# A change to a kernel

A Trainium2 kernel in raw Bass. Each change is traced through the code before it is run; then its result is given, and at the end why.

## The inputs

From the reference program:

~~~python
kernel_name = 'mk_flamingo_gated_d1_seqx_r4_68bb3c'
~~~

The reference program's inputs, by name, type and shape:

~~~text
x: float32 [16, 112, 512]
ctx_512: float32 [16, 375, 128]
g_xattn: float32 [1]
g_ffn: float32 [1]
L0_xattn_Wq: float32 [2048, 512]
L0_xattn_w_kc_q: float32 [16, 128, 384]
L0_xattn_w_kc_kv: float32 [16, 128, 128]
L0_xattn_W_qr: float32 [16, 384, 64]
L0_xattn_W_kr: float32 [16, 128, 64]
L0_xattn_Wo: float32 [512, 2048]
L0_ffn_gate_w: float32 [64, 512]
L0_ffn_gu_w: float32 [64, 256, 512]
L0_ffn_dp_w: float32 [64, 512, 128]
L0_ffn_sh_gate_w: float32 [128, 512]
L0_ffn_sh_up_w: float32 [128, 512]
L0_ffn_sh_down_w: float32 [512, 128]
L0_ffn_sh_gate1_w: float32 [1, 512]
~~~

## The kernel

This version passes the check below. Parts that the changes do not touch are left out, as marked.

~~~python
from contextlib import ExitStack
import numpy as np
import concourse.bass as bass
from concourse import mybir
F32 = mybir.dt.float32
F32R = mybir.dt.float32r
I32 = mybir.dt.int32
U32 = mybir.dt.uint32
ALU = mybir.AluOpType
ACT = mybir.ActivationFunctionType
AX_X = mybir.AxisListType.X
B, S, C = 16, 112, 512
L, D = 375, 128
H, K, Q, R = 16, 128, 384, 64
E, I, TOP = 64, 128, 8
EPS = 1e-5
P = 128
CJ = C // P
# ... lines 19 to 23 left out
GB = 4
# ... lines 25 to 31 left out
TILES = [(rows, n) for places, rows, n in KINDS for _ in range(places)]
CAPS = [rows * n for rows, n in TILES]
# ... lines 34 to 38 left out
ID_AT, W_AT, TO_AT, RW = C, C + 2 * TOP, C + 3 * TOP, C + 4 * TOP
# ... lines 40 to 46 left out
def shape_constants():
# ... lines 48 to 56 left out
    return {
        "c_cos_q": qt(cq), "c_sin_q": qt(sr), "c_cos_k": lt(ck), "c_sin_k": lt(skn),
        "c_ident": np.eye(P, dtype=np.float32),
# ... lines 60 to 62 left out
        "c_minus_half": np.full((P, 1), -0.5, np.float32),
# ... lines 64 to 93 left out
NROWS = 3
# ... lines 95 to 98 left out
NF, NO, NX, NW, NV, NP = 3, 4, 8, 2, 4, 4
# ... lines 100 to 177 left out
def x_bank(b):
    return 4 + b if b < GB else 7
# ... lines 180 to 196 left out
def build(nc, a, out):
    with ExitStack() as ctx:
# ... lines 199 to 202 left out
        bank = [ctx.enter_context(nc.psum_tensor(f"bank{i}", [P, 512], F32)) for i in range(8)]
# ... lines 204 to 206 left out
        v_dram = nc.dram_tensor("v_dram", [H, 2, D, C], F32).ap()
        xn2_dram = nc.dram_tensor("xn2_dram", [B * S, C], F32).ap()
        slot_rows = nc.dram_tensor("slot_rows", [E * SPAN, RW], F32).ap()
        parts = nc.dram_tensor("parts", [SPARE + YR, C], F32).ap()
        base = nc.dram_tensor("base", [B * S, C], F32).ap()
# ... lines 212 to 215 left out
        ident = kept("ident", [P, P])
        before = kept("before", [S, S])
# ... lines 218 to 234 left out
        minus_half = kept("minus_half", [P, 1])
# ... lines 236 to 239 left out
        shared_out = kept("shared_out", [I, C])
# ... lines 241 to 247 left out
        with ExitStack() as late_ctx:
            v_late = [[late_ctx.enter_context(nc.sbuf_tensor(f"v_late{h}{p}", [D, C], F32R)) for p in "hl"]
                      for h in V_LATE_WEIGHTS]
        with ExitStack() as fill_ctx:
            blank = fill_ctx.enter_context(nc.sbuf_tensor("blank", [TR, RW], F32))
            early_rows = [fill_ctx.enter_context(nc.sbuf_tensor(f"early_rows{i}", [S, RW], F32)) for i in range(2)]
# ... lines 254 to 259 left out
        v_w = [[sb(f"v_w{i}{p}", [D, C], F32R) for p in "hl"] for i in range(2)]
        with ExitStack() as wo_ctx:
            wo = [wo_ctx.enter_context(nc.sbuf_tensor(f"wo{i}", [K, C], F32)) for i in range(NO)]
        v_w += [[sb(f"v_w{i}{p}", [D, C], F32R) for p in "hl"] for i in range(2, NV)]
        with ExitStack() as late_ctx:
            v_late += [[late_ctx.enter_context(nc.sbuf_tensor(f"v_late{h}{p}", [D, C], F32R)) for p in "hl"]
                       for h in V_LATE_TOKENS]
        xn_t = [sb(f"xn_t{p}", [P, CJ, GB, S], F32R) for p in "hl"]
        x_sb = [sb(f"x_sb{i}", [S, C]) for i in range(NX)]
# ... lines 269 to 275 left out
        row_inv = sb("row_inv", [P, NP])
        xn1 = [sb(f"xn1{i}", [S, C]) for i in range(2)]
        rows = [sb(f"rows{i}", [S, RW]) for i in range(NROWS)] + early_rows
        xn2_t = sb("xn2_t", [P, CJ, S])
        ln_stats = [sb(f"ln_stats{i}", [S, 16]) for i in range(GB + 1)]
        left = sb("left", [S, E])
        mask = sb("mask", [S, E])
        rank_sb = sb("rank_sb", [S, E])
        scratch_e = sb("scratch_e", [S, TOP, E])
        top = sb("top", [S, TOP])
        top_i = sb("top_i", [S, TOP], U32)
        raised = sb("raised", [S, TOP])
        place = sb("place", [S, TOP])
        pos_i = [sb(f"pos_i{i}", [S, TOP], I32) for i in range(NROWS + 2)]
        small = sb("small", [S, 8])
        with ExitStack() as turn_ctx:
            def turn_sb(name, shape, dt=F32):
                return turn_ctx.enter_context(nc.sbuf_tensor(name, shape, dt))
            q_hk = [[turn_sb(f"q_hk{i}{p}", [K, GT], F32R) for p in "hl"] for i in range(2)]
            q_rope = [turn_sb(f"q_rope{i}", [QW, QC, GT]) for i in range(2)]
            q_sin = turn_sb("q_sin", [QW, QC, GT])
            w_m = [turn_sb(f"w_m{i}", [R, Q + D]) for i in range(NF)]
# ... lines 298 to 303 stand in the diff
        with ExitStack() as expert_ctx:
            def expert_sb(name, shape, dt=F32):
                return expert_ctx.enter_context(nc.sbuf_tensor(name, shape, dt))
            w_ex = [expert_sb(f"w_ex{i}", [P, CJ * 2 * I + C]) for i in range(NE)]
            w_gu = [w[:, 0:CJ * 2 * I].rearrange("p (j i) -> p j i", j=CJ) for w in w_ex]
            w_dp = [w[:, CJ * 2 * I:] for w in w_ex]
            w_gu_s = [[expert_sb(f"w_gu_s{i}{p}", [P, CJ, 2 * I], F32R) for p in "hl"] for i in range(2)]
            w_dp_s = [[expert_sb(f"w_dp_s{i}{p}", [I, C], F32R) for p in "hl"] for i in range(3)]
            xg_t = [[expert_sb(f"xg_t{i}{p}", [P, CJ * CAP], F32R) for p in "hl"] for i in range(2)]
            e_tanh = [expert_sb(f"e_tanh{i}", [I, CAP]) for i in range(2)]
            e_half = [expert_sb(f"e_half{i}", [I, CAP]) for i in range(2)]
            e_inner = [expert_sb(f"e_inner{i}", [I, CAP]) for i in range(2)]
            e_inner_s = [[expert_sb(f"e_inner_s{i}{p}", [I, CAP], F32R) for p in "hl"] for i in range(2)]
        p_in = [kept(f"p_in{i}", [P, KY, C]) for i in range(NC)]
        p_sum = [kept(f"p_sum{i}", [P, C]) for i in range(NC)]
        l_xt = kept("l_xt", [P, CJ, TR])
        sh_t = [kept(f"sh_t{i}", [P, I]) for i in range(2)]
        sh_v = [kept(f"sh_v{i}", [P, I]) for i in range(2)]
        x_g = [kept(f"x_g{i}", [P, 3, RW]) for i in range(3)]
        xs_t = [kept(f"xs_t{i}", [P, CJ, P]) for i in range(2)]
        y_sb = [[kept(f"y_sb{i}{t}", [P, C]) for t in range(3)] for i in range(NY)]
        late_tiles = [[kept(f"{n}{i}", [P, C]) for n in ("xs_late", "base_late")] for i in range(EARLY_TILES, CT)]
# ... lines 326 to 331 left out
        early_base = [kept(f"base_early{i}", [P, C]) for i in range(EARLY_TILES)]
# ... lines 333 to 337 left out
        early_xs = [kept(f"xs_early{i}", [P, C]) for i in range(EARLY_TILES)]
# ... lines 339 to 342 left out
        s_first, s_const, s_late, s_zero = sem("s_first"), sem("s_const"), sem("s_late"), sem("s_zero")
        s_const_k = sem("s_const_k")
        s_tanh, s_pad = sem("s_tanh"), sem("s_pad")
        s_wm_ld = [sem(f"s_wm_ld{i}") for i in range(NF)]
        s_m, s_m_copy, s_m_st = sem("s_m"), sem("s_m_copy"), [sem(f"s_m_st{i}") for i in range(NW)]
# ... lines 348 to 350 left out
        s_x = [sem(f"s_x{i}") for i in range(NX)]
# ... lines 352 to 357 left out
        s_bn1, s_rs1, s_nm1 = sem("s_bn1"), sem("s_rs1"), sem("s_nm1")
# ... lines 359 to 388 left out
        lp = {n: sem(f"s_loop_{n}") for n in ("load", "found", "own", "next", "to", "rows", "turn", "turned",
# ... lines 390 to 393 left out
        s_p_out, p_out_from = s_x[:NC], 16 * B // NX
# ... lines 395 to 400 left out
                eng.wait_ge(s_base_st[i], 16 * GB * (NG // 2))
        def wait_rows_put(eng):
            for x in range(E - NY, E):
                eng.wait_ge(s_put[x % NY], 16 * rows_put(x))
        def take(eng, name, value=1):
            eng.wait_ge(lp[name], value)
            eng.sem_clear(lp[name])
        def behind_loop(eng, body):
            eng.wait_ge(s_rounds, 10)
            n = eng.value_load(rounds[0:1, 0:1], min_val=0, max_val=-(-(B * S - min(CAPS)) // TR))
            with eng.If(n > 0):
                wait_rows_put(eng)
                with eng.Fori(0, n) as r:
                    with eng.Fori(0, E) as x:
                        body(eng, r, x)
        def load_slots(eng, x):
            e = eng.value_load(order[0:1, x:x + 1], min_val=0, max_val=E - 1)
            size, n = TILES[x]
            if x >= NXE:
                eng.wait_ge(s_et, FIRST[x - NXE + 1])
                eng.wait_ge(s_own, 3 * (x - NXE) + 1)
            eng.dma_start(x_g[x % NXE][0:size, 0:n, :], slot_rows.rearrange("(e m) w -> e m w", m=SPAN)
# ... lines 423 to 430 stand in the diff
                sp.dma_start(x_sb[b % NX][:], a["x"][b * S:(b + 1) * S, :]).then_inc(s_x[b % NX], 16)
            def load_wq(n):
                if n < H:
                    if n >= NW:
                        sp.wait_ge(s_wq_lo, n - NW + 1)
                    sp.dma_start(wq[n % NW][:], a["w_q"][n]).then_inc(s_wq_ld[n % NW], 16)
            def load_wcq(n):
                if n < H:
                    if n >= NW:
                        sp.wait_ge(s_wcq_lo, n - NW + 1)
                    sp.dma_start(wcq[n % NW][:], a["w_cq"][n]).then_inc(s_wcq_ld[n % NW], 16)
            def store_wq(n):
                if n < H:
                    sp.wait_ge(s_wq_hi, n + 1)
                    sp.wait_ge(s_wq_lo, n + 1)
                    for p in range(2):
                        sp.dma_start(wq_dram[n, p], wq_s[n % 2][p][:].bitcast(F32)).then_inc(s_wq_st[n % 2], 16)
            def store_wcq(n):
                if n < H:
                    sp.wait_ge(s_wcq_hi, n + 1)
                    sp.wait_ge(s_wcq_lo, n + 1)
                    for p in range(2):
# ... lines 453 to 469 left out
            def load_wm(h):
                if h < H:
                    if h >= NF:
                        sp.wait_ge(s_m, h - NF + 1)
                    sp.dma_start(w_m[h % NF][:], a["w_m"][h]).then_inc(s_wm_ld[h % NF], 16)
            def store_m(h):
                sp.wait_ge(s_m_copy, h + 1)
# ... lines 477 to 511 left out
                    sp.wait_ge(s_xn2_st[row_buffer(b)], 16)
                for h in V_LATE:
                    for p in range(2):
                        sp.dma_start(v_late[h - V_LATE[0]][p][:].bitcast(F32), v_dram[h, p]).then_inc(s_v_late, 16)
            def load_context(b):
                if b:
                    sp.wait_ge(s_krope, 6 * (b - 1) + 3)
                sp.dma_start(kv_raw[:], a["ctx"][b].rearrange("(j p) d -> p j d", p=LP)).then_inc(s_kv, 16)
            def load_base(i):
                for dst, src in ((xs, xn2_dram), (base_in, base)):
                    sp.dma_start(dst[i][:], src[i * P:(i + 1) * P, :]).then_inc(s_base_in, 16)
            def load_early():
                sp.wait_ge(s_o, NG * H)
                for i in range(NROWS + 2):
                    sp.wait_ge(s_xn2_st[i], 16 * max(row_uses(b) for b in range(EARLY_BATCHES) if row_buffer(b) == i))
                sp.wait_ge(s_base_st[0], 16 * 2 * GB)
                sp.wait_ge(s_base_st[1], 16 * GB)
                sp.dma_start(spare[:], a["c_spare"]).then_inc(s_spare, 16)
                for i in range(EARLY_TILES):
                    load_base(i)
            def finish(step, b):
                if step == "norm":
                    sp.wait_ge(s_nm2, b + 1)
# ... lines 535 to 545 stand in the diff
            load_wcq(1)
            for h in range(1, NF):
                load_wm(h)
            load_wq(NW)
            load_context(0)
            sp.dma_start(cos_k[:], a["c_cos_k"]).then_inc(s_const_k, 16)
            sp.dma_start(sin_k[:], a["c_sin_k"]).then_inc(s_const_k, 16)
            def load_late():
                sp.dma_start(gates[:, 0:1], a["g_xattn"].partition_broadcast(P)).then_inc(s_late, 16)
                sp.dma_start(gates[:, 1:2], a["g_ffn"].partition_broadcast(P)).then_inc(s_late, 16)
                for dst, src in ((before, "c_before"), (ones, "c_ones"), (expert, "c_expert"),
                                 (expert_entries, "c_expert_entries"), (own_row, "c_own_row"), (lower_first, "c_lower_first"),
                                 (lower_own, "c_lower_own"), (number, "c_number"), (caps, "c_caps"),
                                 (token_w, "token_w"), (shared_out, "shared_out")):
                    sp.dma_start(dst[:], a[src]).then_inc(s_late, 16)
            def fill_slots(n, tile):
                if n == 0:
                    sp.wait_ge(s_blank, 1)
                sp.wait_ge(s_score, tile)
                sp.dma_start(slot_rows[n * SPAN:n * SPAN + CAP, :].rearrange("(p t) w -> p t w", t=CAP // TR),
                             blank[:].unsqueeze(1).to_broadcast([TR, CAP // TR, RW])).then_inc(s_zero, 16)
            def passes(p):
                for h in range(H if p >= NG - 1 else H - NV):
                    load_v(p * H + h + NV)
            for g in range(NG):
                for h in range(H + 2):
                    if h < H:
# ... lines 573 to 583 left out
                        if g == 0:
                            if h:
                                store_m(h - 1)
                            load_wm(h + NF)
# ... lines 588 to 591 left out
                    if h == (H if g else X_AT):
                        for b in range((g + 1) * GB, min((g + 2) * GB, B)):
                            load_x(b)
# ... lines 595 to 659 left out
                take(eng, "stored")
            behind_loop(sp, body)
            wait_rows_put(sp)
            def load_parts(i):
                if i >= NC:
                    sp.wait_ge(s_p_pair, QC * NQ + i - NC + 1)
                sp.dma_start(p_in[i % NC][:], parts[SPARE + i * P * KY:SPARE + (i + 1) * P * KY, :].rearrange("(p k) c -> p k c", k=KY))\
                    .then_inc(s_p_in[i % NC], 16)
            for i in range(NC):
                load_parts(i)
            for i in range(CT):
                if i + NC < CT:
                    load_parts(i + NC)
                sp.wait_ge(s_p_sum, B + i + 1)
                sp.dma_start(out[i * P:(i + 1) * P, :], p_sum[i % NC][:]).then_inc(s_p_out[i % NC], 16)
            for i in range(NC):
                sp.wait_ge(s_p_out[i], p_out_from + 16 * len(range(i, CT, NC)))
        def tensor(pe):
            def products(out_ap, weights, moving, first, last):
                (wh, wl), (mh, ml) = weights, moving
                pe.matmul(out_ap, wh, mh, start=first, stop=False)
                pe.matmul(out_ap, wh, ml, start=False, stop=False)
# ... lines 682 to 687 stand in the diff
                        pe.wait_ge(s_v_lo, H)
# ... lines 689 to 695 stand in the diff
                pe.wait_ge(s_krope, 6 * b + 4)
                if b == 0:
                    pe.wait_ge(s_v_lo, CONTEXT_AT - FOLD_AT)
                if b == 1:
                    pe.wait_ge(s_v_lo, H)
                if b + GB - 1 < B:
                    pe.wait_ge(s_xlow, b + GB)
                elif b == B - GB + 1:
                    pe.wait_ge(s_route, NR * (B - GB - LEFT[NG - 2]))
                else:
                    pe.wait_ge(s_kt_lo, b)
                for j in range(LJ):
                    m = pe.transpose(bank[7][:, j * LP:(j + 1) * LP], kv_full[:, j, :], ident[0:LP, 0:LP])
                m.then_inc(s_kt, 1)
            def project(g, h):
                n = g * H + h
                if g:
                    pe.wait_ge(s_wq_ld[n % 2], 16 * H // 2 + 32 * ((n - H) // 2 + 1))
                else:
                    pe.wait_ge(s_wq_hi, n + 1)
                    pe.wait_ge(s_wq_lo, n + 1)
                if h:
# ... lines 718 to 745 left out
            def fold_m(h):
                pe.wait_ge(s_wm_ld[h % NF], 16 * (h // NF + 1))
                if h:
                    pe.wait_ge(s_m_copy, h)
                for c in range(QC):
                    m = pe.matmul(bank[6][0:QW, c * D:(c + 1) * D], w_m[h % NF][:, c * QW:(c + 1) * QW],
                                  w_m[h % NF][:, Q:Q + D], start=True, stop=True)
                m.then_inc(s_m, 1)
# ... lines 754 to 760 left out
            def to_context(g, h):
# ... lines 762 to 764 left out
                else:
                    pe.wait_ge(s_m_copy, h + 1)
# ... lines 767 to 786 left out
            def turn_tile(b, t):
# ... lines 788 to 796 left out
                for j in range(LJ):
                    m = pe.transpose(bank[bk][0:LP, j * P:(j + 1) * P], prob[n % NP][:, j * LP:(j + 1) * LP], ident[:])
# ... lines 799 to 851 left out
            def finish(step, b):
                turned, logits, ranks = route_banks(b)
                if step == "turn":
# ... lines 855 to 866 left out
                    for j in range(CJ):
                        m = pe.transpose(bank[turned][:, j * S:(j + 1) * S], rows[row_buffer(b)][:, j * P:(j + 1) * P],
                                         ident[0:S, 0:S])
                    m.then_inc(s_x2tr, 1)
                if step == "router":
                    pe.wait_ge(s_x2t, b + 1)
                    if b in left_over(b // GB) and b < B - GB - LEFT[NG - 2]:
                        pe.wait_ge(s_ctx_lo, NBK * (b // GB + 2) * GB)
                    if 0 < b < B - GB and b not in left_over(b // GB):
                        pe.wait_ge(s_route, NR * (b - 1) + R_MASK)
                    if b in left_over(NG - 2):
                        pe.wait_ge(s_kt_lo, B)
                    for j in range(CJ):
                        m = pe.matmul(bank[logits][0:S, 0:E], xn2_t[:, j, :], token_w[:, j, 0:E],
                                      start=(j == 0), stop=(j == CJ - 1))
                    m.then_inc(s_token, 1)
                if step == "rank":
                    if b == held(NG)[0]:
                        pe.wait_ge(s_pt_lo, RT * B)
                    pe.wait_ge(s_route, NR * b + R_MASK)
                    pe.matmul(bank[ranks][0:S, 0:E], before[:], mask[:], start=True, stop=False)
                    pe.matmul(bank[ranks][0:S, 0:E], ones[:, 0:S], count[:], start=False, stop=True).then_inc(s_rank, 1)
                if step == "order":
                    pe.wait_ge(s_route, NR * b + R_COUNT)
                    pe.matmul(bank[6][0:E, 0:P], count[:], ones[:], start=True, stop=True)
                    pe.matmul(bank[6][0:E, P:P + E], ones[:, 0:E], count[:], start=True, stop=True).then_inc(s_total, 1)
# ... lines 893 to 898 stand in the diff
            for g in range(NG):
# ... lines 900 to 906 stand in the diff
                    if g == 0 and h == CONTEXT_AT:
                        turn_context(0)
                    for step, b in between(g, 2 * h):
                        finish(step, b)
                    for t in {H: (0,), H + 1: (1, 2)}.get(h, ()):
                        score_tile(g, g * GB, t)
                    if h >= 2:
                        to_context(g, h - 2)
                    if g == 0 and h >= FOLD_AT:
                        fold_v(h - FOLD_AT)
                    for step, b in between(g, 2 * h + 1):
                        finish(step, b)
                if g == 0:
                    pe.wait_ge(s_late, LATE_LOADED)
                for t in range(GB * RT + ALL_LAGS):
                    if EARLY_SCORES <= t < GB * RT:
                        score_tile(g, g * GB + t // RT, t % RT)
                    if g == NG - 1 and t == HALF:
                        for h in range(H):
                            out_head(NG - 1, h, "all")
                    if g == NG - 1 and LATE.get(t):
                        finish(*LATE.get(t))
# ... lines 929 to 938 left out
                    if t < GB * RT:
                        b, i = g * GB + t // RT, t % RT
                        if i == 7 and b + GB < B:
                            turn_x(b + GB)
# ... lines 943 to 952 left out
            def turn(x):
                size, tiles = TILES[x]
                pe.wait_ge(s_xg[x % NXE], 16 * (x // NXE + 1))
                for t in range(tiles):
# ... lines 957 to 959 left out
                    for j in range(CJ):
                        m = pe.transpose(bank[n % 3][:, j * size:(j + 1) * size], x_g[x % NXE][0:size, t, j * P:(j + 1) * P],
                                         ident[0:size, 0:size])
# ... lines 963 to 990 left out
            def body(eng, r, x):
                take(eng, "rows")
                for j in range(CJ):
                    m = eng.transpose(bank[0][:, j * TR:(j + 1) * TR], x_g[0][0:TR, 0, j * P:(j + 1) * P], ident[0:TR, 0:TR])
# ... lines 995 to 1005 left out
            def turn_base(i):
# ... lines 1007 to 1010 left out
                for j in range(CJ):
                    m = pe.transpose(bank[i % 2][:, j * P:(j + 1) * P], xs[i][:, j * P:(j + 1) * P], ident[:])
# ... lines 1013 to 1021 left out
            def shared_turn(i):
# ... lines 1023 to 1025 left out
                pe.transpose(bank[4][:, 0:P], sh_w[i % 2][:], ident[:]).then_inc(s_sh_tr, 1)
            def shared_down(i):
                pe.wait_ge(s_sh_wt, NQ + i + 1)
                if i >= 3:
                    pe.wait_ge(s_p_sum, B + i - 2)
                pe.matmul(bank[5 + i % 3][:], sh_wt[i % 2][:], shared_out[:], start=True, stop=False)
                pe.matmul(bank[5 + i % 3][:], ident[:], base_in[i][:], start=False, stop=True).then_inc(s_sh_out, 1)
            for i in range(CT + 2):
                if i < CT:
                    turn_base(i)
                if 1 <= i <= CT:
                    shared_in(i - 1)
                if i >= 2:
                    shared_turn(i - 2)
                    shared_down(i - 2)
        def vector(dve):
            def stats_x(b):
                dve.wait_ge(s_x[b % NX], 16 * (b // NX + 1))
                if b > GB:
                    dve.wait_ge(s_nm1, b)
                st = ln_stats[min(b, GB)]
                dve.bn_stats(st[:, 0:6], x_sb[b % NX][:]).then_inc(s_bn1, 1)
                dve.wait_ge(s_bn1, 2 * b + 1)
# ... lines 1049 to 1058 stand in the diff
                dve.tensor_tensor(xn_t[1][:, :, b % GB, :],
                                  bank[x_bank(b)][:, 0:CJ * S].rearrange("p (j s) -> p j s", j=CJ), xn_t[0][:, :, b % GB, :], ALU.subtract).then_inc(s_xlow, 1)
            def turn_context(b):
                high, low = kv_t[b % 2]
                dve.wait_ge(s_kt_hi, b + 1)
                dve.tensor_tensor(low[:, 0:L], bank[7][:, 0:L], high[:, 0:L], ALU.subtract).then_inc(s_kt_lo, 1)
            def project(n):
                high, low = q_hk[n % 2]
                dve.wait_ge(s_hk_hi, n + 1)
                dve.tensor_tensor(low[:], bank[0][:, 0:GT], high[:], ALU.subtract).then_inc(s_hk_lo, 1)
            def split_wcq(n):
                high, low = wcq_s[n % 2]
                dve.wait_ge(s_wcq_hi, n + 1)
                dve.tensor_tensor(low[:], wcq[n % NW][:], high[:], ALU.subtract).then_inc(s_wcq_lo, 1)
            def fold_v(h):
                high, low = v_w[h % 2]
                dve.wait_ge(s_v_hi, h + 1)
                dve.tensor_tensor(low[:], bank[7][:], high[:], ALU.subtract).then_inc(s_v_lo, 1)
            def latent(n):
                rope, half = q_rope[n % 2], QW // 2
                for c in range(QC):
                    m = QC * n + c
                    other = (1, 0, 2)[c]
# ... lines 1082 to 1089 left out
                    dve.tensor_tensor(rope[:, c, :].rearrange("p (b s) -> p b s", b=GB), src,
                                      cos_q[:, c, :].unsqueeze(1).to_broadcast([QW, GB, S]), ALU.mult).then_inc(s_rope, 1)
                    for at, to, size in ((0, 0, QW),) if c < 2 else ((0, half, half), (half, 0, half)):
                        table = sin_q[at:at + size, other, :].unsqueeze(1).to_broadcast([size, GB, S])
                        dve.tensor_tensor(q_sin[to:to + size, other, :].rearrange("p (b s) -> p b s", b=GB),
                                          src[at:at + size], table, ALU.mult).then_inc(s_rope, 1)
            def to_context(n):
                h = n % H
                dve.wait_ge(s_qd_hi, n + 1)
                dve.tensor_tensor(q_t[1][:, :, h, :], bank[5][:, 0:GT].rearrange("p (b s) -> p b s", b=GB),
                                  q_t[0][:, :, h, :], ALU.subtract).then_inc(s_qd_lo, 1)
# ... lines 1101 to 1113 left out
            def normalise(n):
                i = n % NP
                if SCALED[n][0] == "dve":
                    dve.wait_ge(s_inv, n + 1)
                    dve.tensor_scalar(prob[i][:], prob[i][:], row_inv[:, i:i + 1], None, ALU.mult)\
                       .then_inc(s_scaled["dve"], 1)
            def split_low(b, t):
# ... lines 1121 to 1123 left out
                dve.tensor_tensor(low, bank[3 + n % 2][0:LP, 0:LJ * P].rearrange("p (j r) -> p j r", j=LJ), high,
                                  ALU.subtract).then_inc(s_pt_lo, 1)
            def keep_context(b, blk):
                n, width = b * NBK + blk, min(TB, RT - TB * blk) * P
                dve.wait_ge(s_ctx_hi, n + 1)
                dve.tensor_tensor(q_rows(1, b, blk * TB * P, width), bank[5 + n % 2][:, 0:width],
                                  q_rows(0, b, blk * TB * P, width), ALU.subtract).then_inc(s_ctx_lo, 1)
            def stats_x2(b):
                st = ln_stats[b % GB]
# ... lines 1133 to 1135 left out
                dve.bn_stats(st[:, 0:6], x_sb[b % NX][:]).then_inc(s_bn2, 1)
                dve.wait_ge(s_bn2, 2 * b + 1)
                dve.bn_aggr(st[:, 6:8], st[:, 0:6]).then_inc(s_bn2, 1)
# ... lines 1139 to 1144 left out
            def keep_x2(b):
                x = x_sb[b % NX]
# ... lines 1147 to 1152 left out
                dve.scalar_tensor_tensor(x[:], bank[out_bank(b)][0:S, :], tanh_g[0:S, 0:1], x[:], ALU.mult, ALU.add)\
                   .then_inc(s_x2, 1)
            def choose(b):
                at, lg = NR * b, bank[route_banks(b)[1]][0:S, 0:E]
                row = rows[row_buffer(b)]
# ... lines 1158 to 1169 left out
                dve.tensor_scalar(small[:, 0:1], top[:, 0:1], -1.0, None, ALU.mult).then_inc(s_route, 1)
# ... lines 1171 to 1177 left out
                dve.tensor_tensor(small[:, 3:4], small[:, 2:3], tanh_g[0:S, 1:2], ALU.mult).then_inc(s_route, 1)
                dve.wait_ge(s_route, at + R_EACH + 2)
                dve.tensor_scalar(row[:, W_AT:TO_AT], raised[:], small[:, 3:4], None, ALU.mult).then_inc(s_route, 1)
                dve.tensor_scalar(row[:, TO_AT:RW], own_row[:], float(b * S * KY), None, ALU.add).then_inc(s_route, 1)
            def put_in_place(b):
# ... lines 1183 to 1186 left out
                dve.tensor_tensor(scratch_e[:], scratch_e[:], rank_sb[:].unsqueeze(1).to_broadcast([S, TOP, E]), ALU.mult)\
# ... lines 1188 to 1193 left out
            def finish(step, b):
# ... lines 1195 to 1198 left out
                if step == "norm":
                    st = ln_stats[b % GB]
                    i, earlier = row_buffer(b), row_before(b)
                    if earlier is not None:
                        dve.wait_ge(s_x2tr, earlier + 1)
                        dve.wait_ge(s_xn2_st[i], 16 * row_uses(earlier))
                        dve.wait_ge(s_slots[i], 16 * TOP * row_uses(earlier))
                    dve.wait_ge(s_rs2, 2 * (b + 1))
                    dve.tensor_scalar(rows[i][:, 0:C], x_sb[b % NX][:], st[:, 6:7], st[:, 0:1], ALU.subtract, ALU.mult)\
                       .then_inc(s_nm2, 1)
                if step == "choose":
                    choose(b)
                if step == "place":
                    put_in_place(b)
                if step == "order":
                    dve.wait_ge(s_total, 1)
                    dve.tensor_copy(total[:], bank[6][0:E, 0:P]).then_inc(s_ranked, 1)
                    dve.tensor_tensor(key_own[:], bank[6][0:E, 0:1], lower_own[:], ALU.add).then_inc(s_ranked, 1)
                    dve.tensor_tensor(key[:], bank[6][0:E, P:P + E], lower_first[:], ALU.add).then_inc(s_ranked, 1)
                    dve.wait_ge(s_ranked, 3)
                    dve.tensor_scalar(left[0:E, :], key[:], key_own[:], 0.0, ALU.is_gt, ALU.add, accum_out=place_of[:])\
                       .then_inc(s_ranked, 1)
                    dve.wait_ge(s_ranked, 4)
                    dve.tensor_scalar(at_place[:], expert[0:E, :], place_of[:], None, ALU.is_equal).then_inc(s_ranked, 1)
# ... lines 1223 to 1240 stand in the diff
                        project(g * H + h)
                    if g == 0 and h < H:
                        split_wcq(h)
                    if g == 0 and h > FOLD_AT:
                        fold_v(h - FOLD_AT - 1)
                    if 1 <= h <= H:
                        latent(g * H + h - 1)
                    if g == 0 and h == CONTEXT_AT:
                        turn_context(0)
                    if h == H + 1:
                        for t in range(EARLY_SCORES):
                            score_tile(g * GB * RT + t)
                        for t in range(EARLY_SCORES):
                            reciprocals(g * GB * RT + t)
                    if h >= 2:
                        to_context(g * H + h - 2)
                    for slot in (2 * h, 2 * h + 1):
                        for step, b in between(g, slot):
                            finish(step, b)
                if g == 0:
                    fold_v(H - 1)
                    dve.wait_ge(s_late, LATE_LOADED)
                for t in range(GB * RT + ALL_LAGS):
# ... lines 1264 to 1282 left out
                    if t < GB * RT:
# ... lines 1284 to 1286 left out
                        if b + GB < B:
                            if i == 2:
                                stats_x(b + GB)
                            if i == 5:
                                norm_x(b + GB)
                            if i == 7:
                                turn_x(b + GB)
# ... lines 1294 to 1299 left out
            dve.tensor_tensor(excess[:], bank[7][0:1, E:2 * E], caps[:], ALU.subtract).then_inc(s_rounds, 1)
            dve.wait_ge(s_rounds, 1)
            dve.tensor_scalar(excess[:], excess[:], (TR - 1) / 2, 1.0 / TR, ALU.add, ALU.mult).then_inc(s_rounds, 1)
# ... lines 1303 to 1310 left out
            def turn(x):
                size, tiles = TILES[x]
                high, low = (t[:, 0:CJ * CAPS[x]].rearrange("p (j t) -> p j t", j=CJ) for t in xg_t[x % 2])
                for t in range(tiles):
                    n, part = FIRST[x] + t, slice(t * size, (t + 1) * size)
                    dve.wait_ge(s_et_a, n + 1)
                    dve.tensor_tensor(low[:, :, part], bank[n % 3][:, 0:CJ * size].rearrange("p (j t) -> p j t", j=CJ),
                                      high[:, :, part], ALU.subtract).then_inc(s_et_v, 1)
            def split_expert(x):
                high, low = w_gu_s[x % 2]
                dve.wait_ge(s_ws_a, 2 * x + 1)
                dve.tensor_tensor(low[:], w_gu[x % NE][:], high[:], ALU.subtract).then_inc(s_ws_v, 1)
                high, low = w_dp_s[x % 3]
                dve.wait_ge(s_ws_a, 2 * x + 2)
                dve.tensor_tensor(low[:], w_dp[x % NE][:], high[:], ALU.subtract).then_inc(s_ws_v, 1)
            def inner(x):
# ... lines 1327 to 1330 left out
                dve.scalar_tensor_tensor(half, e_tanh[i][:, 0:cap], 1.0, bank[3][:, 0:cap], ALU.add, ALU.mult)\
# ... lines 1332 to 1334 left out
                dve.scalar_tensor_tensor(both, half, 0.5, bank[4][:, 0:cap], ALU.mult, ALU.mult).then_inc(s_inner, 1)
# ... lines 1336 to 1340 left out
                dve.tensor_tensor(low, both, high, ALU.subtract).then_inc(s_inner, 1)
            def find_own(x):
# ... lines 1343 to 1351 left out
                dve.scalar_tensor_tensor(found[0:size, 0:n, :], row[:, :, ID_AT:W_AT], order_f[0:size, x:x + 1],
                                         row[:, :, W_AT:RW], ALU.is_equal, ALU.mult).then_inc(s_own, 1)
# ... lines 1354 to 1365 left out
            dve.tensor_scalar(l_first, bank[7][0:1, 0:E], float(SPAN), None, ALU.mult).then_inc(s_rounds, 1)
# ... lines 1367 to 1377 left out
            def body(eng, r, x):
                row, at_x = x_g[0][0:TR, 0, :], bass.ds(x, 1)
                take(eng, "load", 32)
                eng.scalar_tensor_tensor(found[0:TR, 0, :], row[:, ID_AT:W_AT], order_f[0:TR, at_x], row[:, W_AT:RW],
                                         ALU.is_equal, ALU.mult).then_inc(lp["found"], 1)
# ... lines 1383 to 1392 left out
                eng.nop().then_inc(lp["rows"], 1)
                take(eng, "tanh")
                eng.scalar_tensor_tensor(e_half[0][:, 0:TR], e_tanh[0][:, 0:TR], 1.0, bank[2][:, 0:TR], ALU.add,
                                         ALU.mult).then_inc(lp["half"], 1)
                take(eng, "half")
                eng.scalar_tensor_tensor(e_inner[0][:, 0:TR], e_half[0][:, 0:TR], 0.5, bank[3][:, 0:TR], ALU.mult,
                                         ALU.mult).then_inc(lp["inner"], 1)
            behind_loop(dve, body)
            def shared_product(i):
# ... lines 1402 to 1404 left out
                dve.scalar_tensor_tensor(weight[:, 1:2], weight[:, 0:1], 1.0, tanh_quarter[:], ALU.add, ALU.mult)\
                   .then_inc(s_sh_v, 1)
                dve.scalar_tensor_tensor(sh_v[i % 2][:], sh_t[i % 2][:], 1.0, gate, ALU.add, ALU.mult).then_inc(s_sh_v, 1)
# ... lines 1408 to 1410 left out
                dve.scalar_tensor_tensor(sh_w[i % 2][:], sh_v[i % 2][:], weight[:, 1:2], up, ALU.mult, ALU.mult)\
# ... lines 1412 to 1424 left out
            dve.tensor_scalar(tanh_quarter[:], tanh_g[:, 1:2], 0.25, None, ALU.mult).then_inc(s_pad, 1)
# ... lines 1426 to 1433 left out
        def scalar(act):
            def turn_x(b):
                act.wait_ge(s_xt, b + 1)
                if b >= GB:
                    act.wait_ge(s_qp, b // GB * H)
                act.activation(xn_t[0][:, :, b % GB, :],
                               bank[x_bank(b)][:, 0:CJ * S].rearrange("p (j s) -> p j s", j=CJ), ACT.Copy).then_inc(s_xhi, 1)
# ... lines 1441 to 1476 left out
            def fold_m(h):
                act.wait_ge(s_m, h + 1)
                if h >= NW:
                    act.wait_ge(s_qd, h - NW + 1)
                    act.wait_ge(s_m_st[h % NW], 16 * (h // NW))
                act.activation(m_w[h % NW][:], bank[6][0:QW, 0:QC * D].rearrange("p (c d) -> p c d", d=D), ACT.Copy)\
                   .then_inc(s_m_copy, 1)
# ... lines 1484 to 1501 left out
                    act.wait_ge(s_ctx, blk - 1)
                act.activation(prob_t[blk % 2][0][:, :, (t % TB) * P:(t % TB + 1) * P],
                               bank[3 + n % 2][0:LP, 0:LJ * P].rearrange("p (j r) -> p j r", j=LJ), ACT.Copy)\
                   .then_inc(s_pt_hi, 1)
            def keep_context(b, blk):
                n, width = b * NBK + blk, min(TB, RT - TB * blk) * P
                act.wait_ge(s_ctx, n + 1)
                act.activation(q_rows(0, b, blk * TB * P, width), bank[5 + n % 2][:, 0:width], ACT.Copy)\
                   .then_inc(s_ctx_hi, 1)
            def fold_v(h):
                act.wait_ge(s_vf, h + 1)
                if h >= 2:
                    act.wait_ge(s_v_st[h % 2], 32 * (h // 2))
                act.activation(v_w[h % 2][0][:], bank[7][:], ACT.Copy).then_inc(s_v_hi, 1)
            def finish(step, b):
                if step == "turn":
                    act.wait_ge(s_x2tr, b + 1)
                    if b:
                        act.wait_ge(s_token, b)
                    act.activation(xn2_t[:], bank[route_banks(b)[0]][:, 0:CJ * S].rearrange("p (j s) -> p j s", j=CJ),
                                   ACT.Copy).then_inc(s_x2t, 1)
                if step == "choose":
# ... lines 1524 to 1529 stand in the diff
            for g in range(NG):
                for h in range(H + 2):
                    if h < H:
# ... lines 1533 to 1539 stand in the diff
                    if g == 0 and h == CONTEXT_AT:
                        turn_context(0)
                    for step, b in between(g, 2 * h):
                        finish(step, b)
                    if h == H + 1:
                        for t in range(EARLY_SCORES):
                            exponentials(g * GB * RT + t)
                    if h >= 2:
                        to_context(g * H + h - 2)
                    if g == 0 and h >= FOLD_AT:
                        fold_v(h - FOLD_AT)
                    for step, b in between(g, 2 * h + 1):
                        finish(step, b)
                if g == 0:
                    act.wait_ge(s_late, LATE_LOADED)
                    act.activation(tanh_g[:], gates[:], ACT.Tanh).then_inc(s_tanh, 1)
                for t in range(GB * RT + ALL_LAGS):
                    n = g * GB * RT + t
                    if g == NG - 1 and t == HALF:
                        for b in held(NG - 1):
                            finish("turn", b)
                            finish("choose", b)
                    if g == NG - 1 and LATE.get(t):
# ... lines 1563 to 1572 left out
                    if t < GB * RT:
                        b, i = g * GB + t // RT, t % RT
                        if i == 7 and b + GB < B:
                            turn_x(b + GB)
# ... lines 1577 to 1666 left out
        def gpsimd(pool):
            def spread(st, s_bn, s_rs, b):
                pool.wait_ge(s_bn, 2 * (b + 1))
                pool.tensor_scalar(st[:, 0:1], st[:, 7:8], EPS, None, ALU.add).then_inc(s_rs, 1)
                pool.wait_ge(s_rs, 2 * b + 1)
                pool.tensor_tensor(st[:, 0:1], st[:, 0:1], minus_half[0:S, :], ALU.pow).then_inc(s_rs, 1)
            def split_wq(n):
                if n < H:
                    high, low = wq_s[n % 2]
                    pool.wait_ge(s_wq_hi, n + 1)
                    pool.tensor_tensor(low[:], wq[n % NW][:], high[:], ALU.subtract).then_inc(s_wq_lo, 1)
            def rope_context(b, step):
                hd = D // 2
                if step == "cos":
# ... lines 1681 to 1686 left out
                    pool.tensor_tensor(kv_full[:], kv_raw[:], cos_k[:], ALU.mult).then_inc(s_krope, 1)
                if step == "sin left":
                    pool.tensor_tensor(kv_tmp[:, :, 0:hd], kv_raw[:, :, hd:D], sin_k[:, :, 0:hd], ALU.mult).then_inc(s_krope, 1)
                if step == "sin right":
                    pool.tensor_tensor(kv_tmp[:, :, hd:D], kv_raw[:, :, 0:hd], sin_k[:, :, hd:D], ALU.mult).then_inc(s_krope, 1)
# ... lines 1692 to 1694 left out
                if step == "low":
                    high, low = kv_r[b % 2]
                    pool.wait_ge(s_krope, 6 * b + 5)
                    pool.tensor_tensor(low[:], kv_full[:], high[:], ALU.subtract).then_inc(s_krope, 1)
# ... lines 1699 to 1703 left out
            def normalise(n):
                i = n % NP
                if SCALED[n][0] == "pool":
                    pool.wait_ge(s_inv, n + 1)
                    pool.tensor_tensor(prob[i][:], prob[i][:], row_inv[:, i:i + 1].to_broadcast([P, L]), ALU.mult)\
# ... lines 1709 to 1713 left out
            def finish(step, b):
                if step == "stats":
                    spread(ln_stats[b % GB], s_bn2, s_rs2, b)
                for k in SCATTERS.get(step, ()):
# ... lines 1718 to 1721 left out
                    pool.indirect_dma_start(slot_rows, bass.IndirectOffsetOnAxis(ap=pos_i[i][:, k:k + 1], axis=0),
                                            rows[i][:], None).then_inc(s_slots[i], 16)
            pool.wait_ge(s_first, 32)
# ... lines 1725 to 1801 left out
def lay_out(x, ctx_512, g_xattn, g_ffn, L0_xattn_Wq, L0_xattn_w_kc_q, L0_xattn_w_kc_kv, L0_xattn_W_qr, L0_xattn_W_kr,
# ... lines 1803 to 1805 left out
    arrays = {
        "x": np.asarray(x).reshape(B * S, C),
# ... lines 1808 to 1811 left out
        "w_m": np.concatenate([np.asarray(L0_xattn_W_qr).transpose(0, 2, 1)[:, :, PERM],
                               np.asarray(L0_xattn_W_kr).transpose(0, 2, 1)], axis=2),
        "w_kv": np.asarray(L0_xattn_w_kc_kv),
        "w_o": np.asarray(L0_xattn_Wo).reshape(C, H, K).transpose(1, 2, 0),
# ... lines 1816 to 1823 left out
def kernel(**inputs):
# ... lines 1825 to 1830 left out
    out = nc.dram_tensor("out", [B * S, C], F32, kind="ExternalOutput").ap()
    build(nc, aps, out)
    r = _run(nc, [{f"in_{n}": v for n, v in arrays.items()}], core_ids=[0])
    return np.asarray(r.results[0]["out"]).reshape(B, S, C)
~~~

## The check

Each version is built for the chip and then run in the instruction-level simulator with its race detector on. The run must end, and the outputs must be finite and agree with the reference within bounds. A version can fail by a data race, a semaphore race, a deadlock, NaN or inf, wrong values, a read of memory that it has not written, or a refusal by the build. The simulator fills memory that was never written with NaN and refuses most reads of bytes that still belong to an earlier tile.

## Change 1, to the kernel above

~~~diff
--- before.py
+++ after.py
@@ -298,6 +298,8 @@
         prob = [sb(f"prob{i}", [P, L]) for i in range(NP)]
         prob_t = [[sb(f"prob_t{i}{p}", [LP, LJ, TB * P], F32R) for p in "hl"] for i in range(2)]
         q_t = [sb(f"q_t{p}", [D, GB, H, S], F32R) for p in "hl"]
+        def xn1_of(b):
+            return rows[b - 2][:, 0:C] if 2 <= b < GB else xn1[b % 2][:]
         def q_rows(part, b, at, width):
             return q_t[part][:, b % GB, :, :].rearrange("d h s -> d (h s)")[:, at:at + width]
         att_ctx.close()
@@ -423,8 +425,6 @@
                          [bass.ds(e, 1), 0:size * n, :].rearrange("one (p t) w -> p (one t) w", t=n))\
                 .then_inc(s_xg[x % NXE], 16)
         def sync(sp):
-            sp.dma_start(ident[:], a["c_ident"]).then_inc(s_first, 16)
-            sp.dma_start(minus_half[:], a["c_minus_half"]).then_inc(s_first, 16)
             def load_x(b):
                 if b >= NX:
                     sp.wait_ge(s_base_st[b // GB % 2], 16 * GB * (b // NX))
@@ -535,11 +535,12 @@
                     i = row_buffer(b)
                     sp.dma_start(xn2_dram[b * S:(b + 1) * S, :], rows[i][:, 0:C]).then_inc(s_xn2_st[i], 16)
                     sp.dma_start(base[b * S:(b + 1) * S, :], x_sb[b % NX][:]).then_inc(s_base_st[b // GB % 2], 16)
-            for b in range(GB):
-                load_x(b)
+            load_x(0)
+            load_x(2)
+            sp.dma_start(minus_half[:], a["c_minus_half"]).then_inc(s_first, 16)
+            sp.dma_start(ident[:], a["c_ident"]).then_inc(s_first, 16)
             load_wq(0)
             load_wcq(0)
-            load_wm(0)
             sp.dma_start(cos_q[:], a["c_cos_q"]).then_inc(s_const, 16)
             sp.dma_start(sin_q[:], a["c_sin_q"]).then_inc(s_const, 16)
             load_wq(1)
@@ -682,6 +683,8 @@
                 return pe.matmul(out_ap, wl, mh, start=False, stop=last)
             def turn_x(b):
                 pe.wait_ge(s_nm1, b + 1)
+                if b == 2:
+                    pe.wait_ge(s_m_copy, 1)
                 if b >= GB:
                     pe.wait_ge(s_kt_lo, b - GB + 1)
                     if b == GB:
@@ -689,7 +692,7 @@
                     if b % GB == 0 and b > GB:
                         pe.wait_ge(s_route, NR * (b - GB - LEFT[b // GB - 2]))
                 for j in range(CJ):
-                    m = pe.transpose(bank[x_bank(b)][:, j * S:(j + 1) * S], xn1[b % 2][:, j * P:(j + 1) * P],
+                    m = pe.transpose(bank[x_bank(b)][:, j * S:(j + 1) * S], xn1_of(b)[:, j * P:(j + 1) * P],
                                      ident[0:S, 0:S])
                 m.then_inc(s_xt, 1)
             def turn_context(b):
@@ -893,6 +896,7 @@
                     pe.wait_ge(s_ranked, 5)
                     pe.matmul(bank[7][:, 0:E], number[:], at_place[:], start=True, stop=True)
                     pe.matmul(bank[7][:, E:2 * E], total[:], at_place[:], start=True, stop=True).then_inc(s_total, 1)
+            fold_m(0)
             pe.wait_ge(s_first, 32)
             for b in range(GB):
                 turn_x(b)
@@ -900,7 +904,7 @@
                 for h in range(H + 2):
                     if h < H:
                         project(g, h)
-                    if g == 0 and h < H:
+                    if g == 0 and 1 <= h < H:
                         fold_m(h)
                     if 1 <= h <= H:
                         latent(g, h - 1)
@@ -1049,10 +1053,10 @@
                 dve.bn_aggr(st[:, 6:8], st[:, 0:6]).then_inc(s_bn1, 1)
             def norm_x(b):
                 st = ln_stats[min(b, GB)]
-                if b >= 2:
+                if b >= GB:
                     dve.wait_ge(s_xt, b - 1)
                 dve.wait_ge(s_rs1, 2 * (b + 1))
-                dve.tensor_scalar(xn1[b % 2][:], x_sb[b % NX][:], st[:, 6:7], st[:, 0:1], ALU.subtract, ALU.mult)\
+                dve.tensor_scalar(xn1_of(b), x_sb[b % NX][:], st[:, 6:7], st[:, 0:1], ALU.subtract, ALU.mult)\
                    .then_inc(s_nm1, 1)
             def turn_x(b):
                 dve.wait_ge(s_xhi, b + 1)
@@ -1223,18 +1227,16 @@
                     dve.wait_ge(s_total, 2)
                     dve.tensor_copy(order[:], bank[7][0:1, 0:E]).then_inc(s_order, 1)
                     dve.tensor_copy(order_f[:], bank[7][:, 0:E]).then_inc(s_order, 1)
+            for b in range(GB):
+                stats_x(b)
+            for b in range(GB):
+                norm_x(b)
+            for b in range(GB):
+                turn_x(b)
             dve.wait_ge(s_first, 32)
             for part in (*kv_t[0], *kv_t[1]):
                 dve.tensor_scalar(part[:, L:L + 1], ident[:, 0:1], 0.0, None, ALU.mult).then_inc(s_pad, 1)
             dve.memset(count[:], 0.0).then_inc(s_pad, 1)
-            for b in range(GB):
-                stats_x(b)
-            norm_x(0)
-            norm_x(1)
-            for b in range(GB):
-                turn_x(b)
-                if b + 2 < GB:
-                    norm_x(b + 2)
             for g in range(NG):
                 for h in range(H + 2):
                     if h < H:
@@ -1524,6 +1526,10 @@
                     act.wait_ge(s_route, NR * b + R_SHIFT)
                     act.activation(raised[:], top[:], ACT.Exp, bias=small[:, 0:1], accum_out=small[:, 1:2])\
                        .then_inc(s_weigh, 1)
+            for b in (1, 3):
+                act.dma_start(x_sb[b][:], a["x"][b * S:(b + 1) * S, :]).then_inc(s_x[b], 16)
+            act.dma_start(w_m[0][:], a["w_m"][0]).then_inc(s_wm_ld[0], 16)
+            fold_m(0)
             split_wq(0)
             for b in range(GB):
                 turn_x(b)
@@ -1533,7 +1539,7 @@
                         split_wq(g * H + h + 1)
                         split_wcq(g * H + h)
                         project(g * H + h)
-                    if g == 0 and h < H:
+                    if g == 0 and 1 <= h < H:
                         fold_m(h)
                     if g == 0 and h == CONTEXT_AT - 1:
                         high_context(0)
~~~

### Trace

1. Hunks in order.
 - Adds `xn1_of(b)`: `rows[0]`, `rows[1]` (columns 0:512) for b = 2, 3; `xn1[b % 2]` otherwise.
 - Removes the first SP loads of `ident` and `minus_half`.
 - SP now issues x 0, x 2, `minus_half`, `ident`; x 1, x 3 and `load_wm(0)` leave SP.
 - PE `turn_x(2)` gains a wait on `s_m_copy` for 1.
 - The PE transpose reads `xn1_of(b)`.
 - PE `fold_m(0)` (bank 6) moves ahead of `s_first`, and the loop starts at h = 1.
 - DVE `norm_x` waits on `s_xt` only for b >= 4 and writes `xn1_of(b)`.
 - DVE runs stats, norms and low splits first; `s_first`, the kv pads and the `count` memset come after.
 - ACT issues x 1, x 3 and `w_m[0]`, then `fold_m(0)`; its loop starts at h = 1.

2. Do the new views fit and have the right partitions? `rows[i]` is [112, 544] F32 with RW = 512 + 32. The slice [112, 512] matches `xn1[i]`, and j = 3 takes columns 384:512. `xn1_of(4)` returns `xn1[0]`, and `xn1_of(15)` returns `xn1[1]`. The function is defined in `build` after both lists, and each call comes later. No new allocation appears.

3. Who writes the bytes before the transpose? `norm_x(2)` writes `rows[0]` and increments `s_nm1` to 3; PE `turn_x(2)` waits for 3. `norm_x(3)` writes `rows[1]`, and PE waits for 4. For b = 0, 1 the targets are `xn1[0]`, `xn1[1]`. Four norms therefore have four distinct buffers, so the absent `s_xt` wait protects nothing there.

4. Is the ring of `xn1` still protected at b = 4 and after? `norm_x(4)` waits for `s_xt` 3 and overwrites `xn1[0]`, whose last reader was `turn_x(0)` (value 1). `norm_x(5)` waits for 4, and the reader of `xn1[1]` gave 2. `norm_x(6)` waits for 5, which is `turn_x(4)`, the last reader of `xn1[0]`. `norm_x(15)` waits for 14, which is `turn_x(13)`. All hold.

5. Can the later use of `rows[0]` overwrite the transpose input? `finish("norm", b)` has no wait when `earlier is None`, so its first write to `rows[0]` leans on earlier order. DVE `turn_x(2)` waits for `s_xhi` 3; ACT reached that after `s_xt` 3, which PE raised on its last transpose of `rows[0]`. DVE `turn_x(3)` gives the same for `rows[1]`. All of this sits ahead of the main loop on DVE, so the write follows the read. Columns 512:544 are not read by the borrowed use.

6. Bank 6 at the start. `x_bank(2)` = 4 + 2 = 6, and `fold_m(0)` writes `bank[6][0:QW, 0:384]`. ACT reads it into `m_w[0]` after `s_m` 1 and raises `s_m_copy` to 1. PE `turn_x(0)` and `turn_x(1)` use banks 4 and 5. PE `turn_x(2)` waits for `s_m_copy` 1 before touching bank 6. The ACT read has completed, so neither an overwrite nor a collision remains.

7. The other direction on bank 6: can `fold_m(1)` overwrite x 2 before its readers finish? Its own wait is only `s_m_copy` 1, already met. `project(0, 0)` precedes it on PE; its x-side wait is in omitted lines. It consumes `xn_t` high and low for all four batches, and earlier the same position ordered `fold_m(0)` behind those readers. The diff leaves it alone, and the fold now first reached in the loop is one head later, so the spacing only grows. DVE still raises `s_xlow` in order 1 to 4.

8. Does `fold_m(0)` read loaded data? PE waits for `s_wm_ld[0]` 16, supplied by the ACT DMA. No identity is used in the fold. `load_wm(3)` refills `w_m[0]` from SP after `s_m` 1, which PE raises after its wait for 16. Increments from two issuing queues on `s_wm_ld[0]` are thus ordered; `fold_m(3)` waits for 32. The DMA page of the Trainium skill warns that two DMAs in flight on one semaphore can fill each other's count; here the second cannot start until the first has landed.

9. The same question for `s_x[1]` and `s_x[3]`. ACT gives 16 each. `load_x(9)` and `load_x(11)` wait for base stores of the first batches, which follow the uses of `x_sb[1]` and `x_sb[3]`, and these follow `stats_x` at 16. Totals stay 32 per semaphore before the final use as `s_p_out`, as `p_out_from` = 16 * 16 / 8 = 32 requires.

10. `s_first` still gets exactly 32, from two SP DMAs. PE waits for 32 before its first transpose. The DVE pad copy reading `ident` keeps its wait ahead of it. The printed gpsimd code waits for 32 before its main work, so `minus_half` is present for `pow`. Stats, norm and low split on DVE read neither constant.

11. Does moving the pads expose an early reader of `kv_t[:, L]` or `count`? DVE emits them before the group loop. Completion still raises `s_pad`; the reader's wait is omitted, but the values are unchanged. `turn_context` on DVE writes 0:L only, disjoint from the pad column. `count` is first updated by routing later in the DVE stream.

12. Is there a cycle? ACT issues three DMAs without waiting, then awaits `s_m` 1. PE's first action is `fold_m(0)`, needing only `w_m[0]`. ACT then copies, splits wq 0 and turns x 0. PE turns 0 and 1 need `s_nm1`, which needs DVE stats and Pool `spread`; Pool needs `s_first`, issued by SP before any SP wait. `norm_x(3)` needs no PE progress, so `turn_x(3)` can be fed. DVE `turn_x(0)` comes after all norms and waits on ACT, which waits on PE `s_xt` 1. SP stops first at `load_wq(2)` on `s_wq_lo` 1, fed by Pool from the ACT split, independent of later SP loads. The graph is acyclic.

13. Fold order in the loop: PE and ACT both skip h = 0 and run 1 to 15, sixteen folds in all. `store_m(0)` at h = 1 waits for `s_m_copy` 1, already available. `m_w[0]` is next written at h = 2 behind `s_qd` 1 and its store wait. `load_wm` still loads heads 1 and 2 up front, and head 3 onward in the loop.

14. Buffers touched earlier: `w_m[0]` was already loaded in SP's opening without a wait, and x 1 and x 3 likewise, so no earlier tenant exists. HWDGE from ACT is legal per the Trainium skill's DMA page. `m_w[0]` is written slightly earlier, at the start, and its allocation is omitted; no printed line shows a conflict.

15. Weighing: the riskiest new access is the bank 6 sharing between `fold_m(0)` and `turn_x(2)`, closed by `pe.wait_ge(s_m_copy, 1)`. Next is the borrowed `rows`, closed through `s_xt`, `s_xhi` and DVE order. Remaining doubt lies in the omitted gpsimd start and the `project` wait. The forecast is a pass.

Verdict before the run: it passes the check (chance of passing: 88 in 100).

### Result

The version passed the check. It also gave the right result on a Trainium2 chip.

## Why change 1 passed

A near version failed with a data race:

~~~text
PsumBankConflict: PSUM bank conflict (core 0): PE WRITE(bank6) and the earlier Activation READ(bank6) both use PSUM bank 6, partitions 0-31, and nothing orders them: the earlier instruction is Activation instruction #4 and engine PE is only synchronized with Activation instructions through #0.
Prior Instruction I-18617 : ACT Activation wait:S[s_m]>=1 out=[dt.float32@m_w0_set:[[384, 128], [1, 384]]] in=[dt.float32@bank6_set:[[512, 128], [1, 384]], 0, 1, 0] func=ActivationFunctionType.Copy  update:S[s_m_copy]++1
[cut]
~~~

From that version to this one:

~~~diff
--- before.py
+++ after.py
@@ -684,4 +684,6 @@
             def turn_x(b):
                 pe.wait_ge(s_nm1, b + 1)
+                if b == 2:
+                    pe.wait_ge(s_m_copy, 1)
                 if b >= GB:
                     pe.wait_ge(s_kt_lo, b - GB + 1)
~~~

Both `fold_m(0)` and x 2 use bank 6, since `x_bank(2)` is 4 + 2 = 6, and moving `fold_m(0)` to the front puts it ahead of x 2. PE fills `bank[6][0:QW, 0:384]`, and ACT copies it into `m_w[0]` and raises `s_m_copy`. PE then transposes batches 0 and 1 into banks 4 and 5, and batch 2 into bank 6. PE's `s_nm1` wait follows the DVE norms, not the ACT copy, so only `if b == 2: pe.wait_ge(s_m_copy, 1)` orders that copy before the overwrite.

The near version lacks just those two lines. The message names ACT's read I-18617, which waits on `s_m`, writes `m_w0` and updates `s_m_copy`, against a PE write of bank 6. The printed part does not name the PE instruction; it is likely a transpose of `turn_x(2)`.

The rule is in the message and the PSUM skill page: two engines on one bank and quadrant must be ordered. Here an early overwrite could also corrupt the values that ACT reads. In the earlier kernel `fold_m(0)` came after all four `turn_x` calls and `project(0, 0)` on PE, so it could not precede x 2; the wait for x 2's readers stands in left-out lines of `project`. This version gave the right result on a chip; no chip run of the near version is shown.

The trace in hindsight. The forecast was right. Step 6 decided it: `bank[6]` is shared by `fold_m(0)` and `turn_x(2)`, and the `s_m_copy` wait closes it. Step 7 is false in "Its own wait is only `s_m_copy` 1": `fold_m(1)` also waits on `s_wm_ld[1]` for 16 (16 * (1 // 3 + 1)). Its conclusion stands. Step 5 is false in saying that `finish("norm", b)` "has no wait when `earlier is None`": it still waits on `s_rs2` for 2 * (b + 1), and only the waits for the buffer's earlier use are skipped. Its conclusion, from `s_xt`, `s_xhi` and the DVE order, stands too. Steps 7, 9, 11, 12 and 14 rested partly on left-out lines: `project`'s x-side wait, the base-store order, the readers of the pads, ACT's wq split and the place of `m_w`. The pass settles for the simulator that no checked race or deadlock came from them; the chip run shows the right result once.

To carry over. When a PSUM-using step is hoisted to the start of a kernel, list every other user of its bank before and after the new position, and check that the next PE writer waits for the evacuating engine's copy, not just for its own input.
